# PSUM layout of the DLRM kernel re-divided by bank, with the transposes, the dense layers and the second half of each trip rescheduled to match

A Trainium2 kernel in raw Bass, reviewed for correctness before it was run.

## The reference

~~~python
import numpy as np
import jax
import jax.numpy as jnp
def _softmax(x, axis=-1):
    return jax.nn.softmax(x, axis=axis)
def _gelu(x):
    return jax.nn.gelu(x, approximate=True)
def _silu(x):
    return jax.nn.silu(x)
def _sigmoid(x):
    return jax.nn.sigmoid(x)
def _layernorm(x, axis=-1, eps=1e-05):
    m = jnp.mean(x, axis=axis, keepdims=True)
    v = jnp.var(x, axis=axis, keepdims=True)
    return (x - m) / jnp.sqrt(v + eps)
def _scatter_add(tgt, idx, src, axis=0):
    return tgt.at[idx].add(src)
def _segment_sum(src, seg, n):
    return jax.ops.segment_sum(src, seg, n)
kernel_name = 'mk_dlrm_tower_d1_rec_r8_c2ff87'
def setup_inputs(seed: int=0):
    np.random.seed(seed)
    _w = jnp.asarray
    def _rec_inputs():
        import jax
        import jax.numpy as jnp
        _tk = jax.random.key(seed)
        dense_ctx = jax.random.normal(jax.random.fold_in(_tk, 190), (2048, 16), jnp.float32)
        ids = jnp.stack([jax.random.randint(jax.random.fold_in(_tk, 200 + f), (2048,), 0, v, jnp.int32) for f, v in enumerate([125000, 12500, 1250, 1250, 12500, 12500, 12500, 1250, 1250, 12500, 1250, 1250, 1250, 12500, 1000, 12500, 1250, 12500, 1000, 1250, 1000, 1250, 1000, 1000, 1250, 1250, 1000])], axis=1)
        tbl_0 = 0.05 * jax.random.normal(jax.random.fold_in(_tk, 500 + 0), (125000, 128), jnp.float32)
        tbl_1 = 0.05 * jax.random.normal(jax.random.fold_in(_tk, 500 + 1), (12500, 128), jnp.float32)
        tbl_2 = 0.05 * jax.random.normal(jax.random.fold_in(_tk, 500 + 2), (1250, 128), jnp.float32)
        tbl_3 = 0.05 * jax.random.normal(jax.random.fold_in(_tk, 500 + 3), (1250, 128), jnp.float32)
        tbl_4 = 0.05 * jax.random.normal(jax.random.fold_in(_tk, 500 + 4), (12500, 128), jnp.float32)
        tbl_5 = 0.05 * jax.random.normal(jax.random.fold_in(_tk, 500 + 5), (12500, 128), jnp.float32)
        tbl_6 = 0.05 * jax.random.normal(jax.random.fold_in(_tk, 500 + 6), (12500, 128), jnp.float32)
        tbl_7 = 0.05 * jax.random.normal(jax.random.fold_in(_tk, 500 + 7), (1250, 128), jnp.float32)
        tbl_8 = 0.05 * jax.random.normal(jax.random.fold_in(_tk, 500 + 8), (1250, 128), jnp.float32)
        tbl_9 = 0.05 * jax.random.normal(jax.random.fold_in(_tk, 500 + 9), (12500, 128), jnp.float32)
        tbl_10 = 0.05 * jax.random.normal(jax.random.fold_in(_tk, 500 + 10), (1250, 128), jnp.float32)
        tbl_11 = 0.05 * jax.random.normal(jax.random.fold_in(_tk, 500 + 11), (1250, 128), jnp.float32)
        tbl_12 = 0.05 * jax.random.normal(jax.random.fold_in(_tk, 500 + 12), (1250, 128), jnp.float32)
        tbl_13 = 0.05 * jax.random.normal(jax.random.fold_in(_tk, 500 + 13), (12500, 128), jnp.float32)
        tbl_14 = 0.05 * jax.random.normal(jax.random.fold_in(_tk, 500 + 14), (1000, 128), jnp.float32)
        tbl_15 = 0.05 * jax.random.normal(jax.random.fold_in(_tk, 500 + 15), (12500, 128), jnp.float32)
        tbl_16 = 0.05 * jax.random.normal(jax.random.fold_in(_tk, 500 + 16), (1250, 128), jnp.float32)
        tbl_17 = 0.05 * jax.random.normal(jax.random.fold_in(_tk, 500 + 17), (12500, 128), jnp.float32)
        tbl_18 = 0.05 * jax.random.normal(jax.random.fold_in(_tk, 500 + 18), (1000, 128), jnp.float32)
        tbl_19 = 0.05 * jax.random.normal(jax.random.fold_in(_tk, 500 + 19), (1250, 128), jnp.float32)
        tbl_20 = 0.05 * jax.random.normal(jax.random.fold_in(_tk, 500 + 20), (1000, 128), jnp.float32)
        tbl_21 = 0.05 * jax.random.normal(jax.random.fold_in(_tk, 500 + 21), (1250, 128), jnp.float32)
        tbl_22 = 0.05 * jax.random.normal(jax.random.fold_in(_tk, 500 + 22), (1000, 128), jnp.float32)
        tbl_23 = 0.05 * jax.random.normal(jax.random.fold_in(_tk, 500 + 23), (1000, 128), jnp.float32)
        tbl_24 = 0.05 * jax.random.normal(jax.random.fold_in(_tk, 500 + 24), (1250, 128), jnp.float32)
        tbl_25 = 0.05 * jax.random.normal(jax.random.fold_in(_tk, 500 + 25), (1250, 128), jnp.float32)
        tbl_26 = 0.05 * jax.random.normal(jax.random.fold_in(_tk, 500 + 26), (1000, 128), jnp.float32)
        _rk = jax.random.fold_in(_tk, 7)
        W_top1 = 0.0521996 * jax.random.normal(jax.random.fold_in(_tk, 801), (367, 512), jnp.float32)
        W_top2 = 0.0441942 * jax.random.normal(jax.random.fold_in(_tk, 802), (512, 256), jnp.float32)
        W_top3 = 0.0625 * jax.random.normal(jax.random.fold_in(_tk, 803), (256, 1), jnp.float32)
        b_top1 = jnp.zeros((512,), jnp.float32)
        b_top2 = jnp.zeros((256,), jnp.float32)
        return (dense_ctx, ids, tbl_0, tbl_1, tbl_2, tbl_3, tbl_4, tbl_5, tbl_6, tbl_7, tbl_8, tbl_9, tbl_10, tbl_11, tbl_12, tbl_13, tbl_14, tbl_15, tbl_16, tbl_17, tbl_18, tbl_19, tbl_20, tbl_21, tbl_22, tbl_23, tbl_24, tbl_25, tbl_26, W_top1, b_top1, W_top2, b_top2, W_top3)
    dense_ctx, ids, tbl_0, tbl_1, tbl_2, tbl_3, tbl_4, tbl_5, tbl_6, tbl_7, tbl_8, tbl_9, tbl_10, tbl_11, tbl_12, tbl_13, tbl_14, tbl_15, tbl_16, tbl_17, tbl_18, tbl_19, tbl_20, tbl_21, tbl_22, tbl_23, tbl_24, tbl_25, tbl_26, W_top1, b_top1, W_top2, b_top2, W_top3 = _rec_inputs()
    def _L0_rec_setup():
        import jax, jax.numpy as jnp
        import numpy as np
        B, F, D = (2048, 27, 128)
        _TRIL_I, _TRIL_J = np.tril_indices(F, k=-1)
        key = jax.random.key(seed)
        features = jax.random.normal(key, (B, F, D), dtype=jnp.float32)
        return {'features': features}
    _L0_rec_all = _L0_rec_setup()
    _L0_rec_in = {k: v for k, v in _L0_rec_all.items() if k in ()}
    del _L0_rec_all
    return {'dense_ctx': dense_ctx, 'ids': ids, 'tbl_0': tbl_0, 'tbl_1': tbl_1, 'tbl_2': tbl_2, 'tbl_3': tbl_3, 'tbl_4': tbl_4, 'tbl_5': tbl_5, 'tbl_6': tbl_6, 'tbl_7': tbl_7, 'tbl_8': tbl_8, 'tbl_9': tbl_9, 'tbl_10': tbl_10, 'tbl_11': tbl_11, 'tbl_12': tbl_12, 'tbl_13': tbl_13, 'tbl_14': tbl_14, 'tbl_15': tbl_15, 'tbl_16': tbl_16, 'tbl_17': tbl_17, 'tbl_18': tbl_18, 'tbl_19': tbl_19, 'tbl_20': tbl_20, 'tbl_21': tbl_21, 'tbl_22': tbl_22, 'tbl_23': tbl_23, 'tbl_24': tbl_24, 'tbl_25': tbl_25, 'tbl_26': tbl_26, 'W_top1': W_top1, 'b_top1': b_top1, 'W_top2': W_top2, 'b_top2': b_top2, 'W_top3': W_top3}
def reference(dense_ctx, ids, tbl_0, tbl_1, tbl_2, tbl_3, tbl_4, tbl_5, tbl_6, tbl_7, tbl_8, tbl_9, tbl_10, tbl_11, tbl_12, tbl_13, tbl_14, tbl_15, tbl_16, tbl_17, tbl_18, tbl_19, tbl_20, tbl_21, tbl_22, tbl_23, tbl_24, tbl_25, tbl_26, W_top1, b_top1, W_top2, b_top2, W_top3):
    import jax
    import jax.numpy as jnp
    def _L0_rec_ref(features):
        import jax, jax.numpy as jnp
        import numpy as np
        B, F, D = (2048, 27, 128)
        _TRIL_I, _TRIL_J = np.tril_indices(F, k=-1)
        xactions = jnp.einsum('bfd,bgd->bfg', features, features)
        activations = xactions[:, _TRIL_I, _TRIL_J]
        return activations
    e = jnp.stack([tbl_0[ids[:, 0]], tbl_1[ids[:, 1]], tbl_2[ids[:, 2]], tbl_3[ids[:, 3]], tbl_4[ids[:, 4]], tbl_5[ids[:, 5]], tbl_6[ids[:, 6]], tbl_7[ids[:, 7]], tbl_8[ids[:, 8]], tbl_9[ids[:, 9]], tbl_10[ids[:, 10]], tbl_11[ids[:, 11]], tbl_12[ids[:, 12]], tbl_13[ids[:, 13]], tbl_14[ids[:, 14]], tbl_15[ids[:, 15]], tbl_16[ids[:, 16]], tbl_17[ids[:, 17]], tbl_18[ids[:, 18]], tbl_19[ids[:, 19]], tbl_20[ids[:, 20]], tbl_21[ids[:, 21]], tbl_22[ids[:, 22]], tbl_23[ids[:, 23]], tbl_24[ids[:, 24]], tbl_25[ids[:, 25]], tbl_26[ids[:, 26]]], axis=1)
    z = _L0_rec_ref(e)
    z = z.reshape(z.shape[0], -1)
    h = jnp.concatenate([z, dense_ctx], axis=1)
    h = jnp.maximum(h @ W_top1 + b_top1, 0.0)
    h = jnp.maximum(h @ W_top2 + b_top2, 0.0)
    y = h @ W_top3
    return y
_drawn_inputs = setup_inputs
def setup_inputs(seed=0):
    import zlib
    import numpy as np
    out = dict(_drawn_inputs(seed))
    spreads = {'b_top1': (0.0, 0.1), 'b_top2': (0.0, 0.1)}
    factors = {}
    for name, (base, spread) in spreads.items():
        noise = np.random.default_rng([zlib.crc32(name.encode()), seed]).standard_normal(out[name].shape)
        drawn = base * np.exp(spread * noise) if base else spread * noise
        out[name] = jnp.asarray(drawn.astype(out[name].dtype))
    for name, factor in factors.items():
        out[name] = (out[name] * factor).astype(out[name].dtype)
    return out
~~~

## The kernel before

This version failed with a data race:

~~~text
PsumBankConflict: PSUM bank conflict (core 0): Activation READ(ps_s) and the earlier PE WRITE(ps_s) both use PSUM bank 1, partitions 0-31, and nothing orders them: the earlier instruction is PE instruction #34 and engine Activation is only synchronized with PE instructions through #16. Two engines may not access one 2048-byte PSUM bank within the same 32-partition quadrant at the same time, reads included and whether or not their bytes overlap (here partitions 0-127 on PE and 0-127 on Activation): the bank is one single-ported RAM per partition and the hardware does not arbitrate. On trn2 the NEFF runs to completion and NRT reports TRAINIUM_NC_ERROR_TYPE_PSUM_COLLISION (NRT_EXEC_COMPLETED_WITH_ERR, code 1004), a colliding read can return corrupted data and a colliding Activation or DVE write is mostly dropped; measured for every pairing of a PE write, an Activation read or write and a DVE read or write in one block, clean across quadrants and across banks. Order the two with a semaphore wait, or put them on different banks. (neuron-cc's scheduler fences such pairs, in a pass concourse does not run; Tile serializes the accesses to each PSUM bank.)
Prior Instruction I-522 :  PE Matmult out=[dt.float32@ps_s_set+256:[[512, 128], [1, 256]]] in=[dt.float32r@one_hot_set+768:[[3840, 125], [1, 256]], dt.float32r@table_lo_set+1920:[[9984, 125], [1, 128]]] start_tensor_calc=False stop_tensor_calc=True tile_size=(128, 128) tile_position=(0, 0)  update:S[one_hot_used]++1
[cut]
~~~

~~~python
from contextlib import ExitStack
import numpy as np
import concourse.bass as bass
from concourse import mybir
F32 = mybir.dt.float32
F32R = mybir.dt.float32r
I32 = mybir.dt.int32
ALU = mybir.AluOpType
ACT = mybir.ActivationFunctionType
P = 128
BATCH = 2048
DIM = 128
NF = 27
ROWS = [125000, 12500, 1250, 1250, 12500, 12500, 12500, 1250, 1250, 12500, 1250, 1250, 1250, 12500,
        1000, 12500, 1250, 12500, 1000, 1250, 1000, 1250, 1000, 1000, 1250, 1250, 1000]
N_SELECTED = 9
SELECTED = sorted(sorted(range(NF), key=lambda f: ROWS[f])[:N_SELECTED], key=lambda f: ROWS[f])
GATHERED = [f for f in range(NF) if f not in SELECTED]
NG = len(GATHERED)
ORDER = GATHERED + SELECTED
TILE = 128
TILES = 2
CHUNK = TILE * TILES
CHUNKS = BATCH // CHUNK
RP = 125
BLOCKS = [ROWS[f] // RP for f in SELECTED]
BLOCK_AT = [sum(BLOCKS[:i]) for i in range(N_SELECTED)]
HALVES = 2 * N_SELECTED
SETS = 3
SET_BLOCKS = max(BLOCKS) // 2
STAGES = 5
SLOT = 32
QUAD = 4
GROUP = 32
GROUPS = TILE // GROUP
NT = NG // 2
PAIRS = NF * (NF - 1) // 2
DENSE = 16
H1, H2 = 512, 256
N1, N2 = H1 // P, H2 // P
CONTRACT = PAIRS + DENSE
KC = -(-CONTRACT // P)
assert all(ROWS[f] % RP == 0 and ROWS[f] // RP % 2 == 0 for f in SELECTED) and NG % 2 == 0
def packed_rows():
    return [(f, g) for g in range(NF - 1) for f in range(g + 1, NF)]
def packing():
    runs, at = [], 0
    for g in range(NF - 1):
        f = g + 1
        while f < NF:
            n = min(NF - f, P - at % P)
            runs.append((g, f, n, at // P, at % P))
            f, at = f + n, at + n
    return runs
RUNS = packing()
REPACK = 16 * (len(RUNS) + 1)
def dlrm_program(nc, ids_gathered, ids_selected, tables, dense_t, w1, b1, w2, b2, w3, y):
    with ExitStack() as ctx:
        def sb(name, shape, dt=F32):
            return ctx.enter_context(nc.sbuf_tensor(name, shape, dt))
        def ps(name, shape):
            return ctx.enter_context(nc.psum_tensor(name, shape, F32))
        def sem(name):
            return ctx.enter_context(nc.semaphore(name))
        ids_all = sb("ids_all", [P, BATCH // P, NG], I32)
        ids_now = sb("ids_now", [P, TILES, NG], I32)
        gathered = sb("gathered", [P, TILES, NG, DIM])
        ids_rep = sb("ids_rep", [P, N_SELECTED, CHUNK], I32)
        table_hi = sb("table_hi", [RP, sum(BLOCKS), DIM], F32R)
        table_lo = sb("table_lo", [RP, sum(BLOCKS), DIM], F32R)
        row_id = sb("row_id", [RP, sum(BLOCKS)])
        one_hot = sb("one_hot", [RP, SETS, SET_BLOCKS, CHUNK], F32R)
        feats = sb("feats", [P, CHUNK, SLOT])
        blocks = sb("blocks", [P, NF - 1, CHUNK])
        raw = blocks[:].rearrange("p g s -> p (g s)")
        packed = sb("packed", [P, KC, CHUNK])
        w1_sb = sb("w1_sb", [P, KC, H1])
        w2_sb = sb("w2_sb", [P, N1, H2])
        w3_sb = sb("w3_sb", [P, N2])
        b1_sb = sb("b1_sb", [P, N1])
        b2_sb = sb("b2_sb", [P, N2])
        h1 = sb("h1", [P, N1, CHUNK])
        h2 = sb("h2", [P, N2, CHUNK])
        y_sb = sb("y_sb", [1, CHUNK])
        ident = sb("ident", [P, P])
        ps_t = ps("ps_t", [P, 2, 2, TILE])
        ps_s = ps("ps_s", [P, 2, CHUNK])
        ps_g = ps("ps_g", [P, 2, 2, 512])
        ps_m = ps("ps_m", [P, 2, 2, CHUNK])
        ids_loaded = sem("ids_loaded")
        ids_staged = sem("ids_staged")
        tiles_begun = sem("tiles_begun")
        descriptors_made = sem("descriptors_made")
        rows_gathered = [sem(f"rows_gathered{j}") for j in range(TILES)]
        ids_rep_loaded = sem("ids_rep_loaded")
        raw_loaded = [sem(f"raw_loaded{i}") for i in range(STAGES)]
        weights_loaded = sem("weights_loaded")
        hi_made = sem("hi_made")
        lo_made = sem("lo_made")
        row_ids_made = sem("row_ids_made")
        ident_zeroed = sem("ident_zeroed")
        ident_made = sem("ident_made")
        pads_zeroed = sem("pads_zeroed")
        one_hot_made = sem("one_hot_made")
        one_hot_used = sem("one_hot_used")
        selected_copied = sem("selected_copied")
        turned = sem("turned")
        turned_copied = sem("turned_copied")
        products_made = sem("products_made")
        blocks_by_act = sem("blocks_by_act")
        blocks_by_dve = sem("blocks_by_dve")
        packed_ready = sem("packed_ready")
        l1_made = sem("l1_made")
        h1_made = sem("h1_made")
        l2_made = sem("l2_made")
        h2_made = sem("h2_made")
        l3_made = sem("l3_made")
        y_made = sem("y_made")
        y_stored = sem("y_stored")
        def at_least(eng, semaphore, value):
            if not isinstance(value, int) or value > 0:
                eng.wait_ge(semaphore, value)
        block = ctx.enter_context(nc.Block())
        @block.sync
        def _(sp):
            def load_ids_rep(k):
                src = ids_selected[:, bass.ds(k * CHUNK, CHUNK)]
                sp.dma_start(ids_rep[:], src.partition_broadcast(P)).then_inc(ids_rep_loaded, 16)
            def pack(k):
                at_least(sp, l1_made, N1 * k)
                sp.dma_start(packed[PAIRS % P:PAIRS % P + DENSE, KC - 1, :],
                             dense_t[:, bass.ds(k * CHUNK, CHUNK)]).then_inc(packed_ready, 16)
                sp.wait_ge(blocks_by_act, TILES * GROUPS * (k + 1))
                sp.wait_ge(blocks_by_dve, TILES * GROUPS * (k + 1))
                for g, f, n, c, p in RUNS:
                    sp.dma_start(packed[p:p + n, c, :], blocks[f:f + n, g, :]).then_inc(packed_ready, 16)
            def store(k):
                sp.wait_ge(y_made, k + 1)
                sp.dma_start(y[:, bass.ds(k * CHUNK, CHUNK)], y_sb[:]).then_inc(y_stored, 16)
            sp.dma_start(ids_all[:], ids_gathered).then_inc(ids_loaded, 16)
            load_ids_rep(0)
            for i, f in enumerate(SELECTED):
                if i >= STAGES:
                    sp.wait_ge(lo_made, i - STAGES + 1)
                sp.dma_start(raw[0:RP, (i % STAGES) * max(BLOCKS) * DIM:][:, 0:BLOCKS[i] * DIM],
                             tables[f].rearrange("(p b) d -> p (b d)", p=RP)).then_inc(raw_loaded[i % STAGES], 16)
            for c in range(KC):
                n = min(P, CONTRACT - c * P)
                sp.dma_start(w1_sb[0:n, c, :], w1[c * P:c * P + n, :]).then_inc(weights_loaded, 16)
            sp.dma_start(w2_sb[:], w2.rearrange("(c p) n -> p c n", p=P)).then_inc(weights_loaded, 16)
            sp.dma_start(w3_sb[:], w3).then_inc(weights_loaded, 16)
            sp.dma_start(b1_sb[:], b1).then_inc(weights_loaded, 16)
            sp.dma_start(b2_sb[:], b2).then_inc(weights_loaded, 16)
            sp.wait_ge(one_hot_made, HALVES)
            load_ids_rep(1)
            pack(0)
            with sp.Fori(1, CHUNKS - 1) as k:
                sp.wait_ge(one_hot_made, HALVES * (k + 1))
                load_ids_rep(k + 1)
                store(k - 1)
                pack(k)
            store(CHUNKS - 2)
            pack(CHUNKS - 1)
            store(CHUNKS - 1)
            sp.wait_ge(y_stored, 16 * CHUNKS)
        @block.gpsimd
        def _(pool):
            pool.memset(ident[:], 0.0).then_inc(ident_zeroed, 1)
            pool.wait_ge(ident_zeroed, 1)
            pool.affine_select(out=ident[:], in_=ident[:], compare_op=ALU.not_equal, fill=1.0, base=0,
                               pattern=[[-1, P]], channel_multiplier=1).then_inc(ident_made, 1)
            for at, n in zip(BLOCK_AT, BLOCKS):
                pool.iota(row_id[:, at:at + n], [[1, n]], base=0, channel_multiplier=n,
                          allow_small_or_imprecise_dtypes=True).then_inc(row_ids_made, 1)
            pool.wait_ge(ids_loaded, 16)
            def gather(k):
                at_least(pool, descriptors_made, k)
                pool.tensor_copy(ids_now[:], ids_all[:, bass.ds(k * TILES, TILES), :]).then_inc(ids_staged, 1)
                pool.wait_ge(ids_staged, k + 1)
                for j in range(TILES):
                    at_least(pool, turned, TILES * NT * (k - 1) + NT * (j + 1))
                    pool.sem_inc(tiles_begun)
                    for s, f in enumerate(GATHERED):
                        last = j == TILES - 1 and s == NG - 1
                        pool.indirect_dma_start(
                            gathered[:, j, s, :], None, tables[f],
                            bass.IndirectOffsetOnAxis(ids_now[:, j, s:s + 1], 0),
                            engine_sem=descriptors_made if last else None).then_inc(rows_gathered[j], 16)
            gather(0)
            with pool.Fori(1, CHUNKS) as k:
                gather(k)
        @block.tensor
        def _(pe):
            def select(k, i):
                if i == 0:
                    at_least(pe, selected_copied, N_SELECTED * k)
                elif i >= 2:
                    pe.wait_ge(selected_copied, N_SELECTED * k + i - 1)
                for h in range(2):
                    pe.wait_ge(one_hot_made, HALVES * k + 2 * i + h + 1)
                    n = BLOCKS[i] // 2
                    for b in range(n):
                        at = BLOCK_AT[i] + h * n + b
                        picks = one_hot[:, (2 * i + h) % SETS, b, :]
                        pe.matmul(ps_s[:, i % 2, :], table_hi[:, at, :], picks, start=(h + b == 0), stop=False)
                        mm = pe.matmul(ps_s[:, i % 2, :], table_lo[:, at, :], picks, start=False,
                                       stop=(h == 1 and b == n - 1))
                    mm.then_inc(one_hot_used, 1)
            def turn(k, j, i):
                if i == 0:
                    pe.wait_ge(rows_gathered[j], 16 * NG * (k + 1))
                at_least(pe, turned_copied, TILES * NT * k + NT * j + i - 1)
                for s in range(2):
                    mm = pe.transpose(ps_t[:, (NT * j + i) % 2, s, :], gathered[:, j, 2 * i + s, :], ident[:])
                mm.then_inc(turned, 1)
            def product(k, j, q):
                if q == 0:
                    pe.wait_ge(turned_copied, TILES * NT * k + NT * (j + 1))
                if q == 0 and j == 0:
                    pe.wait_ge(selected_copied, N_SELECTED * (k + 1))
                n = GROUPS * j + q
                at_least(pe, blocks_by_act, TILES * GROUPS * k + n - 1)
                at_least(pe, blocks_by_dve, TILES * GROUPS * k + n - 1)
                for u in range(GROUP // QUAD):
                    s0 = j * TILE + q * GROUP + u * QUAD
                    four = feats[:, s0:s0 + QUAD, :]
                    out = ps_g[:, n % 2, u // 4, (u % 4) * QUAD * (NF - 1):(u % 4 + 1) * QUAD * (NF - 1)]
                    mm = pe.matmul(out, four.rearrange("p s f -> p (s f)"), four[:, :, 0:NF - 1],
                                   start=True, stop=True)
                mm.then_inc(products_made, 1)
            def layer1(m, n):
                if n == 0:
                    pe.wait_ge(packed_ready, REPACK * (m + 1))
                    at_least(pe, h2_made, N2 * m)
                if n == 2:
                    at_least(pe, y_made, m)
                for c in range(KC):
                    kk = min(P, CONTRACT - c * P)
                    mm = pe.matmul(ps_m[:, n // 2, n % 2, :], w1_sb[0:kk, c, n * P:(n + 1) * P],
                                   packed[0:kk, c, :], start=(c == 0), stop=(c == KC - 1))
                mm.then_inc(l1_made, 1)
            def layer2(m, n):
                if n == 0:
                    pe.wait_ge(h1_made, N1 * (m + 1))
                for c in range(N1):
                    mm = pe.matmul(ps_m[:, 0, n, :], w2_sb[:, c, n * P:(n + 1) * P], h1[:, c, :],
                                   start=(c == 0), stop=(c == N1 - 1))
                mm.then_inc(l2_made, 1)
            def layer3(m):
                pe.wait_ge(h2_made, N2 * (m + 1))
                for c in range(N2):
                    mm = pe.matmul(ps_m[0:1, 1, 0, :], w3_sb[:, c:c + 1], h2[:, c, :],
                                   start=(c == 0), stop=(c == N2 - 1))
                mm.then_inc(l3_made, 1)
            def turn_of_loop(k, dense):
                for i in range(N_SELECTED):
                    select(k, i)
                    if i < NT:
                        turn(k, 0, i)
                for i in range(N_SELECTED, NT):
                    turn(k, 0, i)
                between = [lambda n=n: layer1(k - 1, n) for n in range(N1)] if dense else []
                between += [lambda q=q: product(k, 0, q) for q in range(GROUPS)]
                between += [lambda n=n: layer2(k - 1, n) for n in range(N2)] if dense else []
                for i in range(max(NT, len(between))):
                    if i < len(between):
                        between[i]()
                    if i < NT:
                        turn(k, 1, i)
                for q in range(GROUPS):
                    product(k, 1, q)
                    if q == 0 and dense:
                        layer3(k - 1)
            pe.wait_ge(ident_made, 1)
            pe.wait_ge(hi_made, N_SELECTED)
            pe.wait_ge(lo_made, N_SELECTED)
            pe.wait_ge(pads_zeroed, 1)
            turn_of_loop(0, False)
            pe.wait_ge(weights_loaded, 16 * (KC + 4))
            with pe.Fori(1, CHUNKS) as k:
                turn_of_loop(k, True)
            for n in range(N1):
                layer1(CHUNKS - 1, n)
            for n in range(N2):
                layer2(CHUNKS - 1, n)
            layer3(CHUNKS - 1)
        def copy_blocks(eng, copy, k, n, samples, done):
            if n == 0:
                at_least(eng, packed_ready, REPACK * k)
            eng.wait_ge(products_made, TILES * GROUPS * k + n + 1)
            for s in samples:
                wide = ps_g[SLOT * s:SLOT * s + NF, n % 2, :, 0:4 * QUAD * (NF - 1)]
                src = wide.rearrange("p b (u t g) -> p b u t g", u=4, t=QUAD)[:, :, :, s, :]
                dst = blocks[0:NF, :, n * GROUP:(n + 1) * GROUP].rearrange(
                    "p g (b u t) -> p b u t g", b=2, u=4)[:, :, :, s, :]
                last = copy(dst, src)
            last.then_inc(done, 1)
        @block.scalar
        def _(act):
            def copy(dst, src):
                return act.activation(dst, src, ACT.Copy)
            def copy_selected(k, i):
                if i == 0:
                    at_least(act, products_made, TILES * GROUPS * k)
                act.wait_ge(one_hot_used, HALVES * k + 2 * i + 2)
                copy(feats[:, :, NG + i], ps_s[:, i % 2, :]).then_inc(selected_copied, 1)
            def copy_turned(k, j, i):
                if i == 0:
                    at_least(act, products_made, TILES * GROUPS * (k - 1) + GROUPS * (j + 1))
                act.wait_ge(turned, TILES * NT * k + NT * j + i + 1)
                dst = feats[:, j * TILE:(j + 1) * TILE, 2 * i:2 * i + 2].rearrange("p s f -> p f s")
                copy(dst, ps_t[:, (NT * j + i) % 2, :, :]).then_inc(turned_copied, 1)
            def relu1(m, n):
                if n == 0:
                    at_least(act, l2_made, N2 * m)
                act.wait_ge(l1_made, N1 * m + n + 1)
                act.activation(h1[:, n, :], ps_m[:, n // 2, n % 2, :], ACT.Relu,
                               bias=b1_sb[:, n:n + 1]).then_inc(h1_made, 1)
            def turn_of_loop(k, dense):
                for i in range(N_SELECTED):
                    copy_selected(k, i)
                    if i < NT:
                        copy_turned(k, 0, i)
                for i in range(N_SELECTED, NT):
                    copy_turned(k, 0, i)
                between = [lambda n=n: relu1(k - 1, n) for n in range(N1)] if dense else []
                between += [lambda q=q: copy_blocks(act, copy, k, q, (0, 1), blocks_by_act) for q in range(GROUPS)]
                for i in range(max(NT, len(between))):
                    if i < len(between):
                        between[i]()
                    if i < NT:
                        copy_turned(k, 1, i)
                for q in range(GROUPS, 2 * GROUPS):
                    copy_blocks(act, copy, k, q, (0, 1), blocks_by_act)
            for i in range(N_SELECTED):
                act.wait_ge(raw_loaded[i % STAGES], 16 * (i // STAGES + 1))
                src = raw[0:RP, (i % STAGES) * max(BLOCKS) * DIM:][:, 0:BLOCKS[i] * DIM]
                copy(table_hi[:, BLOCK_AT[i]:BLOCK_AT[i] + BLOCKS[i], :].rearrange("p b d -> p (b d)"),
                     src).then_inc(hi_made, 1)
            act.wait_ge(lo_made, N_SELECTED)
            turn_of_loop(0, False)
            act.wait_ge(weights_loaded, 16 * (KC + 4))
            with act.Fori(1, CHUNKS) as k:
                turn_of_loop(k, True)
            for n in range(N1):
                relu1(CHUNKS - 1, n)
        @block.vector
        def _(dve):
            def make_one_hot(k, i, h):
                if i == 0 and h == 0:
                    dve.wait_ge(ids_rep_loaded, 16 * (k + 1))
                at_least(dve, one_hot_used, HALVES * k + 2 * i + h - SETS + 1)
                n = BLOCKS[i] // 2
                for b in range(n):
                    at = BLOCK_AT[i] + h * n + b
                    last = dve.tensor_scalar(one_hot[:, (2 * i + h) % SETS, b, :], ids_rep[0:RP, i, :],
                                             row_id[:, at:at + 1], None, ALU.is_equal)
                last.then_inc(one_hot_made, 1)
            def relu2(m, n):
                if n == 0:
                    at_least(dve, l3_made, m)
                dve.wait_ge(l2_made, N2 * m + n + 1)
                dve.tensor_scalar(h2[:, n, :], ps_m[:, 0, n, :], b2_sb[:, n:n + 1], 0.0,
                                  ALU.add, ALU.max).then_inc(h2_made, 1)
            def finish(m):
                at_least(dve, y_stored, 16 * m)
                dve.wait_ge(l3_made, m + 1)
                dve.tensor_copy(y_sb[:], ps_m[0:1, 1, 0, :]).then_inc(y_made, 1)
            def turn_of_loop(k, dense):
                for i in range(N_SELECTED):
                    for h in range(2):
                        make_one_hot(k, i, h)
                for q in range(GROUPS):
                    copy_blocks(dve, dve.tensor_copy, k, q, (2, 3), blocks_by_dve)
                if dense:
                    relu2(k - 1, 0)
                    relu2(k - 1, 1)
                for q in range(GROUPS, 2 * GROUPS):
                    copy_blocks(dve, dve.tensor_copy, k, q, (2, 3), blocks_by_dve)
                    if q == GROUPS and dense:
                        finish(k - 1)
            dve.memset(feats[:, :, NF:SLOT], 0.0).then_inc(pads_zeroed, 1)
            for i in range(N_SELECTED):
                src = raw[0:RP, (i % STAGES) * max(BLOCKS) * DIM:][:, 0:BLOCKS[i] * DIM]
                rows = slice(BLOCK_AT[i], BLOCK_AT[i] + BLOCKS[i])
                dve.wait_ge(hi_made, i + 1)
                dve.tensor_tensor(table_lo[:, rows, :].rearrange("p b d -> p (b d)"), src,
                                  table_hi[:, rows, :].rearrange("p b d -> p (b d)").bitcast(F32),
                                  ALU.subtract).then_inc(lo_made, 1)
            dve.wait_ge(lo_made, N_SELECTED)
            dve.wait_ge(row_ids_made, N_SELECTED)
            turn_of_loop(0, False)
            dve.wait_ge(weights_loaded, 16 * (KC + 4))
            with dve.Fori(1, CHUNKS) as k:
                turn_of_loop(k, True)
            relu2(CHUNKS - 1, 0)
            relu2(CHUNKS - 1, 1)
            finish(CHUNKS - 1)
def kernel(**inputs):
    import concourse.bacc as bacc
    from concourse.bass_utils import run_bass_kernel_spmd
    def tril_row(f, g):
        a, b = max(ORDER[f], ORDER[g]), min(ORDER[f], ORDER[g])
        return a * (a - 1) // 2 + b
    x = {name: np.asarray(a) for name, a in inputs.items()}
    w1_rows = [tril_row(f, g) for f, g in packed_rows()] + list(range(PAIRS, CONTRACT))
    laid = {
        "ids_gathered": x["ids"][:, GATHERED].reshape(BATCH // P, P, NG).transpose(1, 0, 2),
        "ids_selected": x["ids"][:, SELECTED].T,
        "dense_t": x["dense_ctx"].T,
        "w1": x["W_top1"][w1_rows],
        "b1": x["b_top1"].reshape(N1, P).T,
        "w2": x["W_top2"],
        "b2": x["b_top2"].reshape(N2, P).T,
        "w3": x["W_top3"].reshape(N2, P).T,
    }
    for f in range(NF):
        laid[f"tbl_{f}"] = x[f"tbl_{f}"]
    nc = bacc.Bacc("TRN2", target_bir_lowering=False, num_devices=1)
    arrays, ap = {}, {}
    for name, a in laid.items():
        arrays[f"{name}_dram"] = np.ascontiguousarray(a)
        ap[name] = nc.dram_tensor(f"{name}_dram", a.shape, mybir.dt.from_np(a.dtype), kind="ExternalInput").ap()
    y = nc.dram_tensor("y_dram", (1, BATCH), F32, kind="ExternalOutput").ap()
    dlrm_program(nc, ap["ids_gathered"], ap["ids_selected"], [ap[f"tbl_{f}"] for f in range(NF)],
                 ap["dense_t"], ap["w1"], ap["b1"], ap["w2"], ap["b2"], ap["w3"], y)
    done = run_bass_kernel_spmd(nc, [arrays], core_ids=[0])
    return done.results[0]["y_dram"].reshape(BATCH, 1)
~~~

## The change

The change gives each group of PSUM traffic its own 2 KiB banks, so that no engine reads a bank while the tensor engine writes it. The transposes share one bank, four features at a time. The selected-feature sums alternate between two whole banks, the pair products keep their four, and the dense layers share the last one. The first dense layer becomes two half-sized steps, and the dense layers hand the single bank back and forth. One list, `SECOND_HALF`, now drives the tensor, scalar and vector engines in the same order.

~~~diff
--- before.py
+++ after.py
@@ -32,16 +32,20 @@
 SLOT = 32
 QUAD = 4
 GROUP = 32
 GROUPS = TILE // GROUP
-NT = NG // 2
+TURNS = [(s, min(4, NG - s)) for s in range(0, NG, 4)]
+NT = len(TURNS)
 PAIRS = NF * (NF - 1) // 2
 DENSE = 16
 H1, H2 = 512, 256
 N1, N2 = H1 // P, H2 // P
 CONTRACT = PAIRS + DENSE
 KC = -(-CONTRACT // P)
-assert all(ROWS[f] % RP == 0 and ROWS[f] // RP % 2 == 0 for f in SELECTED) and NG % 2 == 0
+SECOND_HALF = [("layer1", 0), ("turn", 0), ("product", 0), ("turn", 1), ("layer1", 1), ("turn", 2),
+               ("product", 1), ("turn", 3), ("product", 2), ("turn", 4), ("layer2", 0), ("product", 3),
+               ("layer3", 0), ("product", 4), ("product", 5), ("product", 6), ("product", 7)]
+assert NT <= 5 and all(ROWS[f] % RP == 0 and ROWS[f] // RP % 2 == 0 for f in SELECTED)
 def packed_rows():
     return [(f, g) for g in range(NF - 1) for f in range(g + 1, NF)]
 def packing():
     runs, at = [], 0
@@ -82,12 +86,12 @@
         h1 = sb("h1", [P, N1, CHUNK])
         h2 = sb("h2", [P, N2, CHUNK])
         y_sb = sb("y_sb", [1, CHUNK])
         ident = sb("ident", [P, P])
-        ps_t = ps("ps_t", [P, 2, 2, TILE])
-        ps_s = ps("ps_s", [P, 2, CHUNK])
+        ps_t = ps("ps_t", [P, 4, TILE])
+        ps_s = ps("ps_s", [P, 2, 512])
         ps_g = ps("ps_g", [P, 2, 2, 512])
-        ps_m = ps("ps_m", [P, 2, 2, CHUNK])
+        ps_m = ps("ps_m", [P, 2, CHUNK])
         ids_loaded = sem("ids_loaded")
         ids_staged = sem("ids_staged")
         tiles_begun = sem("tiles_begun")
         descriptors_made = sem("descriptors_made")
@@ -126,9 +130,9 @@
             def load_ids_rep(k):
                 src = ids_selected[:, bass.ds(k * CHUNK, CHUNK)]
                 sp.dma_start(ids_rep[:], src.partition_broadcast(P)).then_inc(ids_rep_loaded, 16)
             def pack(k):
-                at_least(sp, l1_made, N1 * k)
+                at_least(sp, l1_made, 2 * k)
                 sp.dma_start(packed[PAIRS % P:PAIRS % P + DENSE, KC - 1, :],
                              dense_t[:, bass.ds(k * CHUNK, CHUNK)]).then_inc(packed_ready, 16)
                 sp.wait_ge(blocks_by_act, TILES * GROUPS * (k + 1))
                 sp.wait_ge(blocks_by_dve, TILES * GROUPS * (k + 1))
@@ -201,18 +205,19 @@
                     n = BLOCKS[i] // 2
                     for b in range(n):
                         at = BLOCK_AT[i] + h * n + b
                         picks = one_hot[:, (2 * i + h) % SETS, b, :]
-                        pe.matmul(ps_s[:, i % 2, :], table_hi[:, at, :], picks, start=(h + b == 0), stop=False)
-                        mm = pe.matmul(ps_s[:, i % 2, :], table_lo[:, at, :], picks, start=False,
+                        pe.matmul(ps_s[:, i % 2, 0:CHUNK], table_hi[:, at, :], picks, start=(h + b == 0), stop=False)
+                        mm = pe.matmul(ps_s[:, i % 2, 0:CHUNK], table_lo[:, at, :], picks, start=False,
                                        stop=(h == 1 and b == n - 1))
                     mm.then_inc(one_hot_used, 1)
             def turn(k, j, i):
+                first, n = TURNS[i]
                 if i == 0:
                     pe.wait_ge(rows_gathered[j], 16 * NG * (k + 1))
-                at_least(pe, turned_copied, TILES * NT * k + NT * j + i - 1)
-                for s in range(2):
-                    mm = pe.transpose(ps_t[:, (NT * j + i) % 2, s, :], gathered[:, j, 2 * i + s, :], ident[:])
+                at_least(pe, turned_copied, TILES * NT * k + NT * j + i)
+                for s in range(n):
+                    mm = pe.transpose(ps_t[:, s, :], gathered[:, j, first + s, :], ident[:])
                 mm.then_inc(turned, 1)
             def product(k, j, q):
                 if q == 0:
                     pe.wait_ge(turned_copied, TILES * NT * k + NT * (j + 1))
@@ -227,50 +232,49 @@
                     out = ps_g[:, n % 2, u // 4, (u % 4) * QUAD * (NF - 1):(u % 4 + 1) * QUAD * (NF - 1)]
                     mm = pe.matmul(out, four.rearrange("p s f -> p (s f)"), four[:, :, 0:NF - 1],
                                    start=True, stop=True)
                 mm.then_inc(products_made, 1)
-            def layer1(m, n):
-                if n == 0:
+            def layer1(m, half):
+                if half == 0:
                     pe.wait_ge(packed_ready, REPACK * (m + 1))
-                    at_least(pe, h2_made, N2 * m)
-                if n == 2:
                     at_least(pe, y_made, m)
-                for c in range(KC):
-                    kk = min(P, CONTRACT - c * P)
-                    mm = pe.matmul(ps_m[:, n // 2, n % 2, :], w1_sb[0:kk, c, n * P:(n + 1) * P],
-                                   packed[0:kk, c, :], start=(c == 0), stop=(c == KC - 1))
+                else:
+                    pe.wait_ge(h1_made, N1 * m + N1 // 2)
+                for n in range(2):
+                    out = 2 * half + n
+                    for c in range(KC):
+                        kk = min(P, CONTRACT - c * P)
+                        mm = pe.matmul(ps_m[:, n, :], w1_sb[0:kk, c, out * P:(out + 1) * P],
+                                       packed[0:kk, c, :], start=(c == 0), stop=(c == KC - 1))
                 mm.then_inc(l1_made, 1)
-            def layer2(m, n):
-                if n == 0:
-                    pe.wait_ge(h1_made, N1 * (m + 1))
-                for c in range(N1):
-                    mm = pe.matmul(ps_m[:, 0, n, :], w2_sb[:, c, n * P:(n + 1) * P], h1[:, c, :],
-                                   start=(c == 0), stop=(c == N1 - 1))
+            def layer2(m):
+                pe.wait_ge(h1_made, N1 * (m + 1))
+                for n in range(N2):
+                    for c in range(N1):
+                        mm = pe.matmul(ps_m[:, n, :], w2_sb[:, c, n * P:(n + 1) * P], h1[:, c, :],
+                                       start=(c == 0), stop=(c == N1 - 1))
                 mm.then_inc(l2_made, 1)
             def layer3(m):
                 pe.wait_ge(h2_made, N2 * (m + 1))
                 for c in range(N2):
-                    mm = pe.matmul(ps_m[0:1, 1, 0, :], w3_sb[:, c:c + 1], h2[:, c, :],
+                    mm = pe.matmul(ps_m[0:1, 0, :], w3_sb[:, c:c + 1], h2[:, c, :],
                                    start=(c == 0), stop=(c == N2 - 1))
                 mm.then_inc(l3_made, 1)
             def turn_of_loop(k, dense):
                 for i in range(N_SELECTED):
                     select(k, i)
                     if i < NT:
                         turn(k, 0, i)
-                for i in range(N_SELECTED, NT):
-                    turn(k, 0, i)
-                between = [lambda n=n: layer1(k - 1, n) for n in range(N1)] if dense else []
-                between += [lambda q=q: product(k, 0, q) for q in range(GROUPS)]
-                between += [lambda n=n: layer2(k - 1, n) for n in range(N2)] if dense else []
-                for i in range(max(NT, len(between))):
-                    if i < len(between):
-                        between[i]()
-                    if i < NT:
+                for kind, i in SECOND_HALF:
+                    if kind == "turn":
                         turn(k, 1, i)
-                for q in range(GROUPS):
-                    product(k, 1, q)
-                    if q == 0 and dense:
+                    if kind == "product":
+                        product(k, i // GROUPS, i % GROUPS)
+                    if kind == "layer1" and dense:
+                        layer1(k - 1, i)
+                    if kind == "layer2" and dense:
+                        layer2(k - 1)
+                    if kind == "layer3" and dense:
                         layer3(k - 1)
             pe.wait_ge(ident_made, 1)
             pe.wait_ge(hi_made, N_SELECTED)
             pe.wait_ge(lo_made, N_SELECTED)
@@ -278,12 +282,11 @@
             turn_of_loop(0, False)
             pe.wait_ge(weights_loaded, 16 * (KC + 4))
             with pe.Fori(1, CHUNKS) as k:
                 turn_of_loop(k, True)
-            for n in range(N1):
-                layer1(CHUNKS - 1, n)
-            for n in range(N2):
-                layer2(CHUNKS - 1, n)
+            layer1(CHUNKS - 1, 0)
+            layer1(CHUNKS - 1, 1)
+            layer2(CHUNKS - 1)
             layer3(CHUNKS - 1)
         def copy_blocks(eng, copy, k, n, samples, done):
             if n == 0:
                 at_least(eng, packed_ready, REPACK * k)
@@ -302,37 +305,36 @@
             def copy_selected(k, i):
                 if i == 0:
                     at_least(act, products_made, TILES * GROUPS * k)
                 act.wait_ge(one_hot_used, HALVES * k + 2 * i + 2)
-                copy(feats[:, :, NG + i], ps_s[:, i % 2, :]).then_inc(selected_copied, 1)
+                copy(feats[:, :, NG + i], ps_s[:, i % 2, 0:CHUNK]).then_inc(selected_copied, 1)
             def copy_turned(k, j, i):
                 if i == 0:
                     at_least(act, products_made, TILES * GROUPS * (k - 1) + GROUPS * (j + 1))
                 act.wait_ge(turned, TILES * NT * k + NT * j + i + 1)
-                dst = feats[:, j * TILE:(j + 1) * TILE, 2 * i:2 * i + 2].rearrange("p s f -> p f s")
-                copy(dst, ps_t[:, (NT * j + i) % 2, :, :]).then_inc(turned_copied, 1)
-            def relu1(m, n):
-                if n == 0:
-                    at_least(act, l2_made, N2 * m)
-                act.wait_ge(l1_made, N1 * m + n + 1)
-                act.activation(h1[:, n, :], ps_m[:, n // 2, n % 2, :], ACT.Relu,
-                               bias=b1_sb[:, n:n + 1]).then_inc(h1_made, 1)
+                first, n = TURNS[i]
+                dst = feats[:, j * TILE:(j + 1) * TILE, first:first + n].rearrange("p s f -> p f s")
+                copy(dst, ps_t[:, 0:n, :]).then_inc(turned_copied, 1)
+            def relu1(m, half):
+                if half == 0:
+                    at_least(act, l2_made, m)
+                act.wait_ge(l1_made, 2 * m + half + 1)
+                for n in range(2):
+                    out = 2 * half + n
+                    act.activation(h1[:, out, :], ps_m[:, n, :], ACT.Relu,
+                                   bias=b1_sb[:, out:out + 1]).then_inc(h1_made, 1)
             def turn_of_loop(k, dense):
                 for i in range(N_SELECTED):
                     copy_selected(k, i)
                     if i < NT:
                         copy_turned(k, 0, i)
-                for i in range(N_SELECTED, NT):
-                    copy_turned(k, 0, i)
-                between = [lambda n=n: relu1(k - 1, n) for n in range(N1)] if dense else []
-                between += [lambda q=q: copy_blocks(act, copy, k, q, (0, 1), blocks_by_act) for q in range(GROUPS)]
-                for i in range(max(NT, len(between))):
-                    if i < len(between):
-                        between[i]()
-                    if i < NT:
+                for kind, i in SECOND_HALF:
+                    if kind == "turn":
                         copy_turned(k, 1, i)
-                for q in range(GROUPS, 2 * GROUPS):
-                    copy_blocks(act, copy, k, q, (0, 1), blocks_by_act)
+                    if kind == "product":
+                        copy_blocks(act, copy, k, i, (0, 1), blocks_by_act)
+                    if kind == "layer1" and dense:
+                        relu1(k - 1, i)
             for i in range(N_SELECTED):
                 act.wait_ge(raw_loaded[i % STAGES], 16 * (i // STAGES + 1))
                 src = raw[0:RP, (i % STAGES) * max(BLOCKS) * DIM:][:, 0:BLOCKS[i] * DIM]
                 copy(table_hi[:, BLOCK_AT[i]:BLOCK_AT[i] + BLOCKS[i], :].rearrange("p b d -> p (b d)"),
@@ -341,10 +343,10 @@
             turn_of_loop(0, False)
             act.wait_ge(weights_loaded, 16 * (KC + 4))
             with act.Fori(1, CHUNKS) as k:
                 turn_of_loop(k, True)
-            for n in range(N1):
-                relu1(CHUNKS - 1, n)
+            relu1(CHUNKS - 1, 0)
+            relu1(CHUNKS - 1, 1)
         @block.vector
         def _(dve):
             def make_one_hot(k, i, h):
                 if i == 0 and h == 0:
@@ -355,30 +357,28 @@
                     at = BLOCK_AT[i] + h * n + b
                     last = dve.tensor_scalar(one_hot[:, (2 * i + h) % SETS, b, :], ids_rep[0:RP, i, :],
                                              row_id[:, at:at + 1], None, ALU.is_equal)
                 last.then_inc(one_hot_made, 1)
-            def relu2(m, n):
-                if n == 0:
-                    at_least(dve, l3_made, m)
-                dve.wait_ge(l2_made, N2 * m + n + 1)
-                dve.tensor_scalar(h2[:, n, :], ps_m[:, 0, n, :], b2_sb[:, n:n + 1], 0.0,
-                                  ALU.add, ALU.max).then_inc(h2_made, 1)
+            def relu2(m):
+                at_least(dve, l3_made, m)
+                dve.wait_ge(l2_made, m + 1)
+                for n in range(N2):
+                    dve.tensor_scalar(h2[:, n, :], ps_m[:, n, :], b2_sb[:, n:n + 1], 0.0,
+                                      ALU.add, ALU.max).then_inc(h2_made, 1)
             def finish(m):
                 at_least(dve, y_stored, 16 * m)
                 dve.wait_ge(l3_made, m + 1)
-                dve.tensor_copy(y_sb[:], ps_m[0:1, 1, 0, :]).then_inc(y_made, 1)
+                dve.tensor_copy(y_sb[:], ps_m[0:1, 0, :]).then_inc(y_made, 1)
             def turn_of_loop(k, dense):
                 for i in range(N_SELECTED):
                     for h in range(2):
                         make_one_hot(k, i, h)
-                for q in range(GROUPS):
-                    copy_blocks(dve, dve.tensor_copy, k, q, (2, 3), blocks_by_dve)
-                if dense:
-                    relu2(k - 1, 0)
-                    relu2(k - 1, 1)
-                for q in range(GROUPS, 2 * GROUPS):
-                    copy_blocks(dve, dve.tensor_copy, k, q, (2, 3), blocks_by_dve)
-                    if q == GROUPS and dense:
+                for kind, i in SECOND_HALF:
+                    if kind == "product":
+                        copy_blocks(dve, dve.tensor_copy, k, i, (2, 3), blocks_by_dve)
+                    if kind == "layer2" and dense:
+                        relu2(k - 1)
+                    if kind == "layer3" and dense:
                         finish(k - 1)
             dve.memset(feats[:, :, NF:SLOT], 0.0).then_inc(pads_zeroed, 1)
             for i in range(N_SELECTED):
                 src = raw[0:RP, (i % STAGES) * max(BLOCKS) * DIM:][:, 0:BLOCKS[i] * DIM]
@@ -392,10 +392,9 @@
             turn_of_loop(0, False)
             dve.wait_ge(weights_loaded, 16 * (KC + 4))
             with dve.Fori(1, CHUNKS) as k:
                 turn_of_loop(k, True)
-            relu2(CHUNKS - 1, 0)
-            relu2(CHUNKS - 1, 1)
+            relu2(CHUNKS - 1)
             finish(CHUNKS - 1)
 def kernel(**inputs):
     import concourse.bacc as bacc
     from concourse.bass_utils import run_bass_kernel_spmd
~~~

## The check

The check is the build for the chip, then a run in the instruction-level simulator with its race detector on. The run must end, and the outputs must be finite and agree with the reference within bounds. The ways it can end:

A. it passes
B. a data race: two accesses to the same memory (SBUF, PSUM or DRAM) that nothing orders, a PSUM bank conflict among them
C. a semaphore race: a wait that different increments can meet, or an increment or clear that is not ordered with a wait and can change what the wait sees
D. deadlock or hang: instructions wait on each other for ever, whether the build finds the cycle, the simulator stops, or the run times out
E. NaN or inf turns up in an output or on the way
F. wrong values: finite, but they differ from the reference by more than the check allows
G. a read of memory that was never written or still holds another tile's data, or an access out of bounds
H. the build refuses the kernel: no space, an operand or instruction that the hardware rules do not allow, or a check of the builder such as low-precision accumulation
I. the chip stops the program with an error

## The review, before the run

**PSUM space.** `ps_t` [P,4,128] is 1 bank, `ps_s` [P,2,512] is 2, `ps_g` is 4 and `ps_m` [P,2,256] is 1. That makes 8 banks, all of PSUM, each tensor bank-aligned. The Trainium skill's PSUM page forbids two engines in one bank and 32-partition quadrant at once, so each bank needs its own handshake.

**`ps_t`.** `TURNS` is four groups of 4 and one of 2, so NT = 5. `turn` waits `turned_copied >= 10k + 5j + i`, which means every earlier copy is done. `copy_turned` waits `turned >= 10k + 5j + i + 1`. The two alternate strictly. The Pool wait on `turned` uses the same NT.

**`ps_s`.** Bank `i % 2`. `select` with i ≥ 2 waits `9k + i - 1`, so copy i-2 is done. With i = 0 it waits 9k, which also covers i = 1. The scalar engine reads bank 0 for i = 0 while PE fills bank 1 for i = 1. This closes the reported conflict.

**`ps_g`.** Product n waits for both copy counts to reach 8k+n-1, so copy n-2 is done. For n = 0 that is copy 6 of the previous trip, which has the same parity. The scalar engine reads partitions 0-26 and 32-58; the vector engine reads 64-90 and 96-122. The quadrants are disjoint.

**`ps_m`.** This is the new single-bank chain.
- `layer1(m,0)` waits `y_made >= m`, so `finish(m-1)` has read the bank.
- `relu1(m,0)` waits `l1_made >= 2m+1`.
- `layer1(m,1)` waits `h1_made >= 4m+2`.
- `relu1(m,1)` waits `l1_made >= 2m+2`.
- `layer2` waits `h1_made >= 4m+4`.
- `relu2` waits `l2_made >= m+1`.
- `layer3` waits `h2_made >= 2m+2`.
- `finish` waits `l3_made >= m+1`.

No link is missing. The two accumulation groups in the bank run one after the other, so the second `start` clears only bits of a finished sum.

**Changed counts.** `l1_made` now rises 2 per chunk, and `pack` waits `2 * k`. `l2_made` rises 1, and `relu1` waits `m` before overwriting `h1`. `h1_made` stays at 4 and `h2_made` at 2. No stale multiplier is left.

**Deadlock, trip k.**
- PE `turn 1` needs `copy_turned(k,1,0)`, which follows `relu1(k-1,0)`; that needs only `layer1 0`.
- `layer1 1` needs that same relu.
- `turn 2` needs `copy_blocks 0`, whose product is already issued.
- `turn 3` needs `relu1(k-1,1)`, issued after `layer1 1`.
- `layer3` needs `relu2`, which on the vector engine follows copies 0 to 2, all from earlier products.
- Product 4 needs `copy_turned(k,1,4)`, whose predecessors are done.
- Products 5 to 7 need copies 3 to 5; the vector engine's `finish` stands before copy 4, and `layer3` precedes product 4.

On SP, `store(k-1)` and `pack(k)` need only trip k work, and `pack(k-1)` is issued before it. The tail runs `layer1(7,0)`, `layer1(7,1)`, `layer2` and `layer3` against matching relus, and `store(6)` precedes `pack(7)` and `store(7)`.

**SBUF reuse.** `feats` is guarded by `products_made >= 8k`, and tile 1 writes do not touch tile 0 reads. `blocks` is guarded by `packed_ready >= REPACK * k`, a full total. `packed` is guarded by `l1_made`, and `one_hot` by `one_hot_used` over 3 sets (18 halves, divisible by 3). `gathered`, `ids_rep`, `h2` and `y_sb` each have a wait. The raw staging in `blocks` ends with `lo_made >= 9` on both writers.

**Layout and reads.** `TURNS` slices cover features 0-17 and the selected ones 18-26; pads are zeroed. `copy_blocks` reads 416 columns, all written. The W1 row permutation matches `packing`. Only `0:CHUNK` of `ps_s` is read.

**Numerics.** The products and dense layers stay fp32, and the hi/lo table split is unchanged.

**Least trust.** The parts the earlier failure hid deserve it: `ids_now` reuse behind `descriptors_made` from k = 1 on, and the scalar and vector engines' interleaved writes to `blocks`. The bytes are disjoint and the waits exist, so neither gives a concrete fault.

A 82%, B 7%, C 2%, D 3%, E 1%, F 2%, G 1%, H 1%, I 1%.

Forecast: A

## The result

The version failed with a data race.

~~~text
RaceCondition: Single-core race (core 0)
WRITE(ids_now) without proper synchronization with prior op READ(ids_now) that updates rows_gathered0 to 16, but this WRITE only waited on rows_gathered0 >= 0.
Prior Instruction I-231 :  PL DMACopy out=[dt.float32@gathered_set:[[4608, 128], [1, 128]]] in=[dt.float32@tbl_0_dram_set:[[128, 125000], [1, 128]], dt.int32@ids_now_set:[[36, 128], [1, 1]], R[Pool_last_index_229]] queue=qPoolDynamic mode=Copy oob_is_err=True cce_op=AluOpType.bypass single_packet=False ant_dge_precooked=False  update:S[rows_gathered0]+=16
Current Instruction I-344 :  PL TensorCopy out=[dt.int32@ids_now_set:[[36, 128], [1, 36]]] in=[dt.int32@ids_all_set:R[Pool_tmp_351][[288, 128], [1, 36]]]  update:S[ids_staged]++1
~~~

## The repair

A later version passed the same check. Against the failing version:

~~~diff
--- before.py
+++ after.py
@@ -66,7 +66,7 @@
             return ctx.enter_context(nc.psum_tensor(name, shape, F32))
         def sem(name):
             return ctx.enter_context(nc.semaphore(name))
-        ids_all = sb("ids_all", [P, BATCH // P, NG], I32)
+        ids_all = sb("ids_all", [P, BATCH // P * NG], I32)
         ids_now = sb("ids_now", [P, TILES, NG], I32)
         gathered = sb("gathered", [P, TILES, NG, DIM])
         ids_rep = sb("ids_rep", [P, N_SELECTED, CHUNK], I32)
@@ -94,7 +94,6 @@
         ids_loaded = sem("ids_loaded")
         ids_staged = sem("ids_staged")
         tiles_begun = sem("tiles_begun")
-        descriptors_made = sem("descriptors_made")
         rows_gathered = [sem(f"rows_gathered{j}") for j in range(TILES)]
         ids_rep_loaded = sem("ids_rep_loaded")
         raw_loaded = [sem(f"raw_loaded{i}") for i in range(STAGES)]
@@ -178,18 +177,15 @@
                           allow_small_or_imprecise_dtypes=True).then_inc(row_ids_made, 1)
             pool.wait_ge(ids_loaded, 16)
             def gather(k):
-                at_least(pool, descriptors_made, k)
-                pool.tensor_copy(ids_now[:], ids_all[:, bass.ds(k * TILES, TILES), :]).then_inc(ids_staged, 1)
-                pool.wait_ge(ids_staged, k + 1)
                 for j in range(TILES):
                     at_least(pool, turned, TILES * NT * (k - 1) + NT * (j + 1))
+                    pool.tensor_copy(ids_now[:, j, :], ids_all[:, bass.ds((k * TILES + j) * NG, NG)]).then_inc(ids_staged, 1)
+                    pool.wait_ge(ids_staged, TILES * k + j + 1)
                     pool.sem_inc(tiles_begun)
                     for s, f in enumerate(GATHERED):
-                        last = j == TILES - 1 and s == NG - 1
                         pool.indirect_dma_start(
                             gathered[:, j, s, :], None, tables[f],
-                            bass.IndirectOffsetOnAxis(ids_now[:, j, s:s + 1], 0),
-                            engine_sem=descriptors_made if last else None).then_inc(rows_gathered[j], 16)
+                            bass.IndirectOffsetOnAxis(ids_now[:, j, s:s + 1], 0)).then_inc(rows_gathered[j], 16)
             gather(0)
             with pool.Fori(1, CHUNKS) as k:
                 gather(k)
@@ -404,7 +400,7 @@
     x = {name: np.asarray(a) for name, a in inputs.items()}
     w1_rows = [tril_row(f, g) for f, g in packed_rows()] + list(range(PAIRS, CONTRACT))
     laid = {
-        "ids_gathered": x["ids"][:, GATHERED].reshape(BATCH // P, P, NG).transpose(1, 0, 2),
+        "ids_gathered": x["ids"][:, GATHERED].reshape(BATCH // P, P, NG).transpose(1, 0, 2).reshape(P, -1),
         "ids_selected": x["ids"][:, SELECTED].T,
         "dense_t": x["dense_ctx"].T,
         "w1": x["W_top1"][w1_rows],
~~~

## Which parts matter

Each of these was run through the same check:

- only the part of the repair at lines 69 to 69 (from `ids_all = sb("ids_all", [P, BATCH // P, NG], I32)`) of the failing version: was refused by the build ("IndexError: too many indices for AP: access pattern is 2-dimensional, but 3 were indexed /   line 424, in kernel: dlrm_program(nc, ap["ids_gathered"], ap["ids_selected"], [ap[f"tbl_{f}"] for f in range(NF)], /   line 170, in dlrm_program: @block.gpsimd")
- only the part of the repair at lines 181 to 192 (from `at_least(pool, descriptors_made, k)`) of the failing version: was refused by the build ("IndexError: For AP AP { tensor: Py(0x7f2930d21440), offset: Int(0), ap: BoxedI64Pairs([[288, 128], [18, 16], [1, 18]]), const_val: None, runtime_checks: RuntimeChecks(None), dep_tracking_offset: None }, index DynSlice(start=0, size=18, step=1), with start_max=0, for dimension 1 is out of range [0, 16). This range may be overly conservative - you can refine it with nc.s_assert_within/ge/le() /   line 421, in kernel: dlrm_program(nc, ap["ids_gathered"], ap["ids_selected"], [ap[f"tbl_{f}"] for f in range(NF)], /   line 170, in dlrm_program: @block.gpsimd")
- only the part of the repair at lines 407 to 407 (from `"ids_gathered": x["ids"][:, GATHERED].reshape(BATCH // P, P, NG).trans`) of the failing version: failed with a data race, as before
- the repair without its part at lines 69 to 69 (from `ids_all = sb("ids_all", [P, BATCH // P, NG], I32)`) of the failing version: was refused by the build ("IndexError: For AP AP { tensor: Py(0x7f69e8c1d4e0), offset: Int(0), ap: BoxedI64Pairs([[288, 128], [18, 16], [1, 18]]), const_val: None, runtime_checks: RuntimeChecks(None), dep_tracking_offset: None }, index DynSlice(start=0, size=18, step=1), with start_max=0, for dimension 1 is out of range [0, 16). This range may be overly conservative - you can refine it with nc.s_assert_within/ge/le() /   line 420, in kernel: dlrm_program(nc, ap["ids_gathered"], ap["ids_selected"], [ap[f"tbl_{f}"] for f in range(NF)], /   line 169, in dlrm_program: @block.gpsimd")
- the repair without its part at lines 97 to 97 (from `descriptors_made = sem("descriptors_made")`) of the failing version: passed the check
- the repair without its part at lines 407 to 407 (from `"ids_gathered": x["ids"][:, GATHERED].reshape(BATCH // P, P, NG).trans`) of the failing version: passed the check

## Why

**The fault.** Two lines of `gather` decide it:

- `at_least(pool, descriptors_made, k)`
- `pool.tensor_copy(ids_now[:], ids_all[:, bass.ds(k * TILES, TILES), :]).then_inc(ids_staged, 1)`

The copy overwrites all of `ids_now`, both tiles. The indirect DMAs of the previous chunk take their row numbers from that buffer. Each of those DMAs reports completion on `rows_gathered[j]`, and the copy waits for none of those completions. Its only guard is `descriptors_made`, which `engine_sem=descriptors_made if last else None` attaches to the last of the 36 gathers of a chunk.

**How the message arises.** The prior instruction writes `gathered` at offset 0 from `tbl_0`, reads `ids_now` at offset 0, and takes `rows_gathered0` to 16. That is the first gather of `gather(0)`, j = 0, s = 0. The current instruction reads `ids_all` at a register offset, so it is the copy inside the `Fori`. Its first trip is k = 1.

Up to that point the Pool engine has learned nothing about `rows_gathered0`. The two `turned` waits in `gather(0)` have the values 10·(−1) + 5 = −5 and 10·(−1) + 10 = 0, and `at_least` skips both. In trip 1 the first `turned` wait, for 5, comes after the copy. Hence "only waited on rows_gathered0 >= 0". On later trips the last `turned` waits already passed cover only chunk k−2, so the gathers of chunk k−1 are just as uncovered.

The change left these lines alone; it altered only the value of NT in the `turned` wait. They also stand in the version before, whose run stopped at the PSUM conflict.

**What cures it.** The part at lines 181 to 192 moves the copy below the `turned` wait and makes one copy per tile, `ids_now[:, j, :]`. For k = 1, j = 0 the wait is `turned` ≥ 5. The tensor engine gets there only through `turn(0, 0, 0)`, which waits for `rows_gathered[0]` ≥ 16·18·1 = 288, that is, all 18 gathers of the tile. For j = 1 the wait is 10, behind 288 on `rows_gathered[1]`. In general, the wait for tile j of trip k implies 288·k on that tile's semaphore. The split matters because the j = 0 wait says nothing of the previous chunk's gathers for tile 1. `ids_staged` now rises by 2 per chunk, and its wait follows as `TILES * k + j + 1`.

This is a real order through the DMAs' completions, so it cures the fault as the checker sees it and does not merely hide it.

**What the part runs decide.** Lines 181 to 192 alone were refused by the build, because the new slice indexes a flat `ids_all`. Line 69 makes it flat, and line 69 alone was also refused. The two go together, and line 69 only serves the indexing. The repair passed without line 97, so the leftover semaphore declaration is harmless. It passed without line 407 too, and that line alone failed as before, so the host reshape has nothing to do with the race. Lines 69 and 181 to 192 together without both of the others: not run.

No part of the repair touches the new PSUM layout or the dense chain. The later version passed with them as they are.

**Not settled.** The message does not say whether the checker gives no weight to `engine_sem` at all, or only none for the earlier DMAs that do not carry it. Putting `engine_sem` on all 36 gathers, or keeping the `descriptors_made` wait beside the moved copy: not run.

## On a chip

Not settled. The Trainium skill's page "DMA: Bandwidth & Descriptors" says GpSimd-issued DMAs have their descriptors built in software on Q7 cores, so if the indices are read there and `descriptors_made` marks the end of that work for all 36 gathers, the old wait would protect `ids_now`. Nothing shown says what `engine_sem` guarantees; if an index read came after the copy, a gather would silently fetch the next chunk's rows.

## The review in hindsight

The review named the right buffer and the right semaphore under least trust: "`ids_now` reuse behind `descriptors_made` from k = 1 on". It then closed the matter with "the waits exist, so neither gives a concrete fault", gave B 7% and forecast A. That step took the presence of a wait for an order, without asking what the wait proves about the DMAs that read the buffer.

The code shows the gap. `engine_sem=descriptors_made if last else None` marks one DMA of 36, while completion goes to `.then_inc(rows_gathered[j], 16)`. Counting the Pool engine's waits before the trip 1 copy gives −5 and 0 for `turned`, both skipped, so nothing is known of `rows_gathered0`. The SBUF line lists `gathered`, `ids_rep`, `h2` and `y_sb` as guarded and leaves `ids_now` out.

Its trace of the PSUM banks and the dense chain stands: the repair left those lines alone and passed.

## What to carry to other kernels

An index buffer of an indirect DMA is an operand that the DMA reads, and here the race detector asked for that DMA's completion semaphore before the buffer was overwritten. Before such a buffer is refilled, count what the refilling engine has waited for, directly or through another engine, on the semaphores of all the DMAs that read it, and where several DMAs share a semaphore, whether the wait is for their full total; a different semaphore on the last DMA did not count here for the first one. When one buffer serves several tiles with separate semaphores, refill each tile's part behind that tile's own wait. Once a reported race is removed, check the unchanged lines too, since a run that stops at its first fault says nothing of those behind it.
